# A change to a kernel

A Trainium2 kernel in raw Bass. Each change is traced through the code before it is run; then its result is given, and at the end why.

## The inputs

The reference program's inputs, by name, type and shape:

~~~text
x: float32 [8, 256, 128]
ctx_1024: float32 [8, 512, 128]
mask_1x1xSxS2_ik0: int32 [1, 1, 256, 512]
mask_Bx1x1xS2_if1: int32 [8, 1, 1, 512]
L0_xattn_wq: float32 [128, 128]
L0_xattn_bq: float32 [128]
L0_xattn_wk: float32 [128, 128]
L0_xattn_bk: float32 [128]
L0_xattn_wv: float32 [128, 128]
L0_xattn_bv: float32 [128]
L0_xattn_wo: float32 [128, 128]
L0_xattn_bo: float32 [128]
L0_ffn_W_in: float32 [128, 512]
L0_ffn_b_in: float32 [512]
L0_ffn_W_out: float32 [512, 128]
L0_ffn_b_out: float32 [128]
L1_xattn_wq: float32 [128, 128]
L1_xattn_bq: float32 [128]
L1_xattn_wk: float32 [128, 128]
L1_xattn_bk: float32 [128]
L1_xattn_wv: float32 [128, 128]
L1_xattn_bv: float32 [128]
L1_xattn_wo: float32 [128, 128]
L1_xattn_bo: float32 [128]
L1_ffn_gate_w: float32 [128, 8]
L1_ffn_gate_b: float32 [8]
L1_ffn_w1: float32 [8, 128, 512]
L1_ffn_b1: float32 [8, 512]
L1_ffn_w2: float32 [8, 512, 128]
L1_ffn_b2: float32 [8, 128]
L1_ffn_ws1: float32 [128, 512]
L1_ffn_bs1: float32 [512]
L1_ffn_ws2: float32 [512, 128]
L1_ffn_bs2: float32 [128]
L2_xattn_Wq_w: float32 [128, 128]
L2_xattn_Wq_b: float32 [128]
L2_xattn_Wk_w: float32 [128, 128]
L2_xattn_Wk_b: float32 [128]
L2_xattn_Wv_w: float32 [128, 128]
L2_xattn_Wv_b: float32 [128]
L2_xattn_Wo_w: float32 [128, 128]
L2_xattn_Wo_b: float32 [128]
L2_ffn_ln1_scale: float32 [128]
L2_ffn_ln1_shift: float32 [128]
L2_ffn_wq: float32 [128, 128]
L2_ffn_wk: float32 [128, 128]
L2_ffn_wv: float32 [128, 128]
L2_ffn_wo: float32 [128, 128]
L2_ffn_bo: float32 [128]
L2_ffn_ln2_scale: float32 [128]
L2_ffn_ln2_shift: float32 [128]
L2_ffn_gate_w: float32 [128, 8]
L2_ffn_w1: float32 [8, 128, 256]
L2_ffn_w2: float32 [8, 128, 256]
L2_ffn_w3: float32 [8, 256, 128]
L3_xattn_Wv: float32 [8, 8]
L3_xattn_Wk: float32 [8, 8]
L3_xattn_Wq: float32 [8, 8]
L3_xattn_Wo: float32 [128, 128]
L3_xattn_bo: float32 [128]
L3_ffn_Wr: float32 [8, 128]
L3_ffn_br: float32 [8]
L3_ffn_W1: float32 [8, 512, 128]
L3_ffn_b1: float32 [8, 512]
L3_ffn_W2: float32 [8, 128, 512]
L3_ffn_b2: float32 [8, 128]
L3_ffn_ln_w: float32 [128]
L3_ffn_ln_b: float32 [128]
~~~

## The kernel

This version passes the check below. Parts that the changes do not touch are left out, as marked.

~~~python
from contextlib import ExitStack
import concourse.bass as bass
from concourse import mybir
F32 = mybir.dt.float32
F32R = mybir.dt.float32r
BF16 = mybir.dt.bfloat16
I32 = mybir.dt.int32
U32 = mybir.dt.uint32
ALU = mybir.AluOpType
ACT = mybir.ActivationFunctionType
AX = mybir.AxisListType
B, S, D, SK = 8, 256, 128, 512
H, DH = 16, 8
NT = B * S // 128
# ... lines 15 to 42 left out
NEXT_FFN = {"A1": "F1", "AS": "F2", "A3": "F3"}
# ... lines 44 to 89 left out
class Counts:
    def __init__(self):
# ... lines 92 to 94 left out
        for ph in PHASES:
            self.per[ph] = att_counts(ph) if ph in ATT else ffn_counts(ph)
            self.base[ph] = dict(total)
            for name, n in self.per[ph].items():
                total[name] = total.get(name, 0) + n * (B if ph in ATT else NBLK)
# ... lines 100 to 102 left out
    def at(self, name, ph, b, k=0):
# ... lines 104 to 121 left out
def batches(body):
    for b in range(B):
        body(Batch(b), b == 0, b == B - 1)
def build(nc, t, out):
    cnt = Counts()
    with ExitStack() as ctx:
# ... lines 128 to 178 left out
        w_att = {a: sb(f"w_{a}", [128, 4, 128]) for a in ("A0", "A1", "A3")}
# ... lines 180 to 211 left out
        aw1 = sb("aw1", [128, 2, 4])
        amx_b = sb("amx_b", [128, B])
        aall = sb("aall", [128, 8])
        awq = w_ffn[:, 5120:5632]
        awo = sb("awo", [128, 2, 4])
        svec = sb("svec", [128, 8])
        hmax = sb("hmax", [128, 8])
        boutb = sb("boutb", [128, D])
        ps_s = [ctx.enter_context(nc.psum_tensor(f"ps_s{i}", [128, 512], F32)) for i in range(3)]
        ps_t = [ctx.enter_context(nc.psum_tensor(f"ps_t{i}", [128, 512], F32)) for i in range(3)]
        ps_h = [*ps_t, ps_s[2]]
        ps_o = [*ps_s, ps_t[0]]
        ps_av = ctx.enter_context(nc.psum_tensor("ps_av", [128, 512], F32))
        ps_m = ctx.enter_context(nc.psum_tensor("ps_m", [128, 512], F32))
        scratch = {n: nc.dram_tensor(f"{n}_parts", (2, H * STRIP, w), F32).ap() for n, w in (("q", S), ("k", SK))}
        ctx_in = [sem(f"ctx_in{p}") for p in range(2)]
        q_saved = [sem(f"q_saved{p}") for p in range(2)]
        k_saved = [sem(f"k_saved{p}") for p in range(2)]
        stacked = [[sem(f"stacked{p}_{g}") for g in range(NG)] for p in range(2)]
        strips_filled = [sem(f"strips_filled{p}") for p in range(2)]
        rows_made = sem("rows_made")
        rows_filled = sem("rows_filled")
        mask_saved = [sem(f"mask_saved{p}") for p in range(2)]
        mask_in = sem("mask_in")
        loaded_first = sem("loaded_first")
        bv_widened = sem("bv_widened")
        bias_made = sem("bias_made")
        loaded = sem("loaded")
        bd_loaded = sem("bd_loaded")
        watt_in = {a: sem(f"watt_in_{a}") for a in ("A1", "A2", "AS")}
        w_in = {ph: sem(f"w_in_{ph}") for ph in ("F0", "F1", "F2", "F3")}
        setup_pool = sem("setup_pool")
        pool_chain = sem("pool_chain")
        dve_chain = sem("dve_chain")
        w1_across = sem("w1_across")
        w1_rounded = sem("w1_rounded")
        w1_turned = sem("w1_turned")
        w1_back = sem("w1_back")
        vaug_set = [sem(f"vaug_set{p}") for p in range(2)]
        keys_loaded = sem("keys_loaded")
        max_given = sem("max_given")
        max_across = sem("max_across")
        max_found = sem("max_found")
        max_all = sem("max_all")
        svec_done = sem("svec_done")
        x_biased = sem("x_biased")
        x_shifted = sem("x_shifted")
        bias_scaled = sem("bias_scaled")
        x_loaded = [sem(f"x_loaded{p}") for p in range(2)]
        stored = sem("stored")
        ATTS = [p for p in PHASES if p in ATT]
        def loads_until(ph, bt):
            return 16 * 2 * (ATTS.index(ph) * (B // 2) + bt.half + 1)
        def saved(ph, bt):
            return 16 * 3 * (ATTS.index(ph) * (B // 2) + bt.half + 1)
        def context_in(ph, bt):
            n = sum(a != "AS" for a in ATTS[:ATTS.index(ph)])
            return 16 * (n * (B // 2) + bt.half + 1)
        def wait(eng, name, value):
            if not (isinstance(value, int) and value <= 0):
                eng.wait_ge(sig[name], value)
        def seen(ph, kt):
            return 128 * kt if ph == "AS" else 0
        def pairs(ph):
            return ATT[ph]["nk"] // (2 * 128)
        def unit(ph, g, n):
            return HG * pairs(ph) * g + n
        def led(ph, bt, g):
            return ph in ("A2", "A3") and bt.b == 0 and g < 2
        def unit_at(ph, k, half):
            if pairs(ph) == 2:
                return 2 * k + half
            return {0: 0, 3: 2}[k] + half if k in (0, 3) else None
        def turned_in(what, ph, bt):
# ... lines 286 to 295 stand in the diff
        def following(ph, bt, n):
            if bt.b + n < B:
                return ph, bt + n
            return ("AS" if ph == "A2" else None), Batch(bt.b + n - B)
        def next_keys(ph, bt):
            return ("A1", Batch(0)) if ph == "A0" and bt.b == B - 1 else following(ph, bt, 2)
        def next_values(ph, bt):
            if (ph, bt.b) == ("A1", 0):
                return None, None
            return ("A1", Batch(0)) if ph == "A0" and bt.b == B - 1 else following(ph, bt, 1)
        def preceding(ph, bt, n):
            if bt.b >= n:
                return ph, bt + -n
            return ("A2", Batch(bt.b - n + B)) if ph == "AS" else (None, None)
        def group_before(ph, bt, g, n):
            return (ph, bt, g - n) if g >= n else (*preceding(ph, bt, 1), g - n + NG)
        def unit_after(ph, bt, last, g, n):
            return (ph, bt, g + n) if g + n < NG else (*following(ph, bt, 1), g + n - NG)
        def turns(ph):
            return (E + 1, 3) if ph == "F1" else (E, 2)
        def first_weights(ph, e):
            if ph == "F2":
                return w_ffn[:, 0:4096].rearrange("p (t e f) -> p t e f", t=2, e=E)[:, :, e, :]
            return w_ffn[:, 512 * e:512 * (e + 1)].rearrange("p (t f) -> p t f", t=2)
        def place(ph, e):
            return e + 1 if ph == "F3" and e > BIAS_BEHIND else e
        def normed(ph, blk):
            att = BEHIND[ph]
            return cnt.at("rstd_done", att, 2 * blk + 1, cnt.per[att]["rstd_done"] - 1)
        def halves(buf):
            return buf.rearrange("p (t f) -> p t f", t=2)
        block = ctx.enter_context(nc.Block())
        @block.sync
        def _(sp):
            x_tiles = t["x"].rearrange("b (q p) d -> p (b q) d", p=128)
            def load_attention(a, done):
                for i, w in enumerate("qkvo"):
                    if a == "A0" and w != "k" or a == "A1" or a == "A3" and w == "o":
                        sp.dma_start(w_att[a][:, i, :], t[f"{a}_{w}"]).then_inc(done, 16)
                if a in BIASED:
                    for i, w in enumerate("qkv"):
                        sp.dma_start(b_att[a][:, i:i + 1], t[f"{a}_b{w}"].rearrange("(d o) -> d o", o=1)).then_inc(done, 16)
                sp.dma_start(bo_att[a][:, :], t[f"{a}_bo"].rearrange("(o d) -> o d", o=1)).then_inc(done, 16)
            def fill_rows(p):
                for n, fill in (("q", rows_q), ("k", rows_k)):
                    sp.dma_start(scratch[n][p].rearrange("(h r) w -> h r w", h=H)[:, 0:FIXED, :], fill).then_inc(strips_filled[p], 16)
            def load_rest():
                for a in ("A2", "AS", "A3"):
                    load_attention(a, loaded)
                for i, w in enumerate(("ln1_scale", "ln1_shift", "ln2_scale", "ln2_shift")):
                    sp.dma_start(ln_cols[:, i:i + 1], t[w].rearrange("(d o) -> d o", o=1)).then_inc(loaded, 16)
                for i, w in enumerate(("F1_gate", "F2_gate", "F3_gate")):
                    sp.dma_start(gate[:, i, :], t[w]).then_inc(loaded, 16)
                for i, w in enumerate(("F1_gate_b", "F3_gate_b")):
                    sp.dma_start(gate_bb[:, i, :], t[w].rearrange("(o e) -> o e", o=1).to_broadcast([128, E])).then_inc(loaded, 16)
                for i, w in enumerate(("ln_w", "ln_b")):
                    sp.dma_start(lnw[:, i, :], t[w].rearrange("(o e) -> o e", o=1).to_broadcast([128, D])).then_inc(loaded, 16)
                sp.dma_start(boutb[:, :], t["F0_b2"].rearrange("(o e) -> o e", o=1).to_broadcast([128, D])).then_inc(loaded, 16)
                sp.dma_start(mask_q[:, :, :].bitcast(I32), t["mask_q"].rearrange("(c p) k -> p c k", p=128)).then_inc(loaded, 16)
                sp.dma_start(mask_T_i, t["mask_T"].rearrange("(c p) q -> p c q", p=128)).then_inc(loaded, 16)
            def load_heads():
                for i, w in enumerate("qkv"):
                    for h in range(H):
                        sp.dma_start(w_att["A3"][DH * h:DH * h + DH, i, DH * h:DH * h + DH], t[f"A3_{w}"]).then_inc(bd_loaded, 16)
            def load_ffn(ph, part):
                done = w_in[ph]
                if ph == "F0":
                    sp.dma_start(w_ffn[:, 0:512], t["F0_w1"]).then_inc(done, 16)
                    sp.dma_start(w_ffn[:, 512:1024].rearrange("p (c d) -> p c d", c=4), t["F0_w2"].rearrange("(c p) d -> p c d", p=128)).then_inc(done, 16)
                    sp.dma_start(b1c[:, 0:4], t["F0_b1"]).then_inc(done, 16)
                    return
                if part == 0:
                    wait(sp, "y_ready", cnt.start("y_ready", ph))
# ... lines 369 to 445 left out
            for ph in PHASES:
# ... lines 447 to 479 left out
                def body(bt, first, last):
                    nph, nbt = following(ph, bt, 2)
                    cph, cbt = following(ph, bt, 3)
                    if nph:
                        if nph == "A3":
                            save_mask(nbt)
                        if nph != "AS":
                            save_k(nph, nbt)
                        if cph and cph != "AS":
                            next_context(cph, cbt)
                        save_q(nph, nbt)
                        if nph == "AS":
                            save_k(nph, nbt)
                        wait(sp, "st_ready", cnt.at("st_ready", ph, bt, cnt.per[ph]["st_ready"] - 1))
                        load_strips(nph, nbt)
# ... lines 495 to 510 left out
        def _(pool):
# ... lines 512 to 548 left out
            def saved_last(saves, ph, bt):
                if bt.b:
                    pool.wait_ge(saves[1 - bt.parity], saved(ph, bt + -1))
                elif ph != "A0":
                    pool.wait_ge(saves[1], saved(ATTS[ATTS.index(ph) - 1], Batch(B - 1)))
            def split_k(ph, bt):
                nk = ATT[ph]["nk"]
                saved_last(k_saved, ph, bt)
                pool.wait_ge(sig["k_read"], cnt.at("k_read", ph, bt))
                pool.tensor_copy(k_hi[:, 0:nk], kf[:, 0:nk]).then_inc(sig["k_hi_done"], 1)
                pool.wait_ge(sig["k_hi_done"], cnt.at("k_hi_done", ph, bt))
                pool.tensor_tensor(k_lo[:, 0:nk], kf[:, 0:nk], k_hi[:, 0:nk].bitcast(F32), ALU.subtract).then_inc(sig["k_lo_done"], 1)
# ... lines 561 to 573 left out
                pool.tensor_tensor(part[1], neg, part[0], ALU.subtract).then_inc(sig["msplit"], 1)
            def add_queries(ph, bt, g):
                wait(pool, "mt_read", cnt.at("mt_read", ph, bt, g))
                pool.tensor_tensor(qmx[:, g % 2, :], mturn[:, :], qst[bt.parity][:, g, :].bitcast(F32), ALU.add).then_inc(sig["mq_done"], 1)
            def normalise_batch(ph, bt):
                src = y_tok if ph == "AS" else x_tok
                if ph == "AS":
                    wait(pool, "rstd_done", cnt.at("rstd_done", "A2", bt, 1))
                elif ph == "A1":
                    wait(pool, "rstd_done", cnt.at("rstd_done", "F0", bt.b // 2, bt.b % 2))
                elif ph in LED:
                    wait(pool, "rstd_done", cnt.at("rstd_done", LED[ph], bt.b // 2))
                else:
                    wait(pool, "rstd_done", bt.b // 2 + 2 if ph == "A0" else cnt.start("rstd_done", ph))
                wait(pool, "xt_ready", cnt.at("xt_ready", ph, bt) - 1)
                for q in range(QT):
                    n = bt.b * QT + q
                    ins = pool.tensor_scalar(xn[:, q, :], src[:, n, :], mv[:, n, 0:1], rstd[:, n:n + 1], ALU.subtract, ALU.mult)
                ins.then_inc(sig["xn_done"], 1)
            def normalise_inner(ph, bt):
                pool.wait_ge(sig["rstd_done"], cnt.at("rstd_done", ph, bt, 0))
                for q in range(QT):
                    n = bt.b * QT + q
                    ins = pool.tensor_scalar(y_tok[:, n, :], x_tok[:, n, :], mv[:, n, 0:1], rstd[:, n:n + 1], ALU.subtract, ALU.mult)
                ins.then_inc(sig["inner_done"], 1)
            def add_bias(ph, bt):
                dst = (y_tok if ph == "AS" else x_tok)[:, bt.b * QT:(bt.b + 1) * QT, :]
                wait(pool, "bias_ready", cnt.at("bias_ready", ph, 0))
                wait(pool, "xn_done", cnt.at("xn_done", ph, bt))
                pool.tensor_tensor(dst, dst, bo_bc[:, ATTS.index(ph) % 2:ATTS.index(ph) % 2 + 1, :].to_broadcast([128, QT, D]), ALU.add)\
                    .then_inc(sig["bias_in"], 1)
            def low_weights(ph, blk, e):
                wh, wl = w_parts[e % turns(ph)[1]]
                pool.wait_ge(sig["wh_done"], cnt.at("wh_done", ph, blk, e))
                pool.tensor_tensor(halves(wl), first_weights(ph, e), halves(wh.bitcast(F32)), ALU.subtract).then_inc(sig["wl_done"], 1)
            def low_tokens(ph, blk):
                pool.wait_ge(sig["fxt_read"], cnt.at("fxt_read", ph, blk))
                pool.tensor_tensor(x_lo[:, :], xfT[:, :], x_hi[:, :].bitcast(F32), ALU.subtract).then_inc(sig["xl_done"], 1)
            def result_power(ph, bt):
                power(ph, bt, 0, bt.b * QT, QT)
                if ph == "A2" or ph == "A0" and bt.b < B - 1:
                    normalise_inner(ph, bt)
            def attention(ph):
                b0, b1 = Batch(0), Batch(1)
                if ph in LED:
                    if ph == "A1":
                        split_maxima(ph, b0, 0)
                        add_queries(ph, b0, 0)
                    split_maxima(ph, b0, 1)
                elif ph == "A0":
                    split_k(ph, b0)
                    split_q(ph, b0)
                    first_power(1)
                    normalise_batch(ph, b1)
                    setup_rest()
                    set_values()
                    split_maxima(ph, b0, 0)
                    add_queries(ph, b0, 0)
                    split_maxima(ph, b0, 1)
                def body(bt, first, last):
                    nph, nbt = following(ph, bt, 2)
                    pph, pbt = preceding(ph, bt, 1)
                    ppph, ppbt = preceding(ph, bt, 2)
                    for g in range(NG):
                        ahead = unit_after(ph, bt, last, g, 2)
                        nxt = unit_after(ph, bt, last, g, 1)
                        adds = nxt[0] and nxt[0] != "AS"
                        if ph == "A0" and (bt.b, g) in ((0, 1), (0, 3), (1, 1)):
                            first_power({(0, 1): 2, (0, 3): 3, (1, 1): 4}[(bt.b, g)])
                        if g == 0:
                            if first and ph != "AS" and ph not in LED:
                                split_k(ph, b1)
                                split_q(ph, b1)
                        if g == 1:
# ... lines 648 to 656 stand in the diff
                            normalise_batch(nph, nbt)
                        if g == 3:
                            if pph:
                                result_power(pph, pbt)
                            if adds:
                                add_queries(*nxt)
                            if nph:
                                split_q(nph, nbt)
                        elif adds:
                            add_queries(*nxt)
                        if ahead[0]:
                            split_maxima(*ahead)
                        if g == 3 and nph == "AS":
                            split_k(nph, nbt)
                        if last and ph == "A0" and g in (1, 2, 3):
                            bias_tokens(g - 1)
                        if last and ph in NEXT_FFN:
                            if g == 2:
                                pool.wait_ge(w_in[NEXT_FFN[ph]], W_PARTS[NEXT_FFN[ph]] * 16)
                                low_weights(NEXT_FFN[ph], 0, 0)
                            if g == 3:
                                low_weights(NEXT_FFN[ph], 0, 1)
                                low_tokens(NEXT_FFN[ph], 0)
                batches(body)
                if ph == "A0":
                    result_power(ph, Batch(B - 1))
            def experts(ph):
                ne, turn = turns(ph)
                def lead(e):
                    ph_next, b0, b1 = {"F1": "A2", "F2": "A3"}[ph], Batch(0), Batch(1)
                    for part in ("mid", "end"):
                        what = LEADS[ph].get((e, part))
                        if what == "K0":
                            split_k(ph_next, b0)
                            normalise_batch(ph_next, b1)
                        elif what == "Q0":
                            split_q(ph_next, b0)
                        elif what == "V0" and ph_next == "A3":
                            prepare_masks(b1)
                        elif what == "K1":
                            split_k(ph_next, b1)
                        elif what == "Q1":
                            split_q(ph_next, b1)
                        elif what == "MT":
                            split_maxima(ph_next, b0, 0)
                            add_queries(ph_next, b0, 0)
                def shift_tokens(blk):
                    wait(pool, "xn_done", cnt.at("xn_done", ph, blk))
                    dst = x_tok[:, TB * blk:TB * (blk + 1), :]
                    pool.tensor_tensor(dst, dst, lnw[:, 1:2, :].to_broadcast([128, TB, D]), ALU.add).then_inc(x_shifted, 1)
                def body(blk, last):
                    leads = last and ph in LEADS
                    if leads:
                        if ph == "F2":
                            prepare_masks(Batch(0))
                        normalise_batch({"F1": "A2", "F2": "A3"}[ph], Batch(0))
                    for e in range(turn, ne if last else ne + turn):
                        low_weights(ph, blk + e // ne, e % ne)
                        if blk == 0 and e == turn + 1:
                            result_power(BEHIND[ph], Batch(B - 1))
                        if ph == "F3" and e == turn + 2:
                            shift_tokens(blk)
                        if leads:
                            lead(e - turn)
                    if leads:
                        for e in range(ne - turn, ne):
                            lead(e)
                    if not last:
                        low_tokens(ph, blk + 1)
                    if ph == "F3":
                        power_of_result(blk)
                    else:
                        power(ph, blk, 0, blk * TB, TB)
                if turn == 3:
# ... lines 731 to 747 left out
            for ph in PHASES:
                if ph in ATT:
                    attention(ph)
                elif ph == "F0":
                    b0, b1 = Batch(0), Batch(1)
                    split_k("A1", b1)
# ... lines 754 to 765 left out
        def _(act):
# ... lines 767 to 774 left out
            def misc(what, ph, bt):
                nk = ATT[ph]["nk"]
                if what == "XT":
                    wait(act, "xt_ready", cnt.at("xt_ready", ph, bt))
                    wait(act, "v_ready", cnt.at("v_ready", ph, bt) - 1)
                    wait(act, "q_ready", cnt.at("q_ready", ph, bt) - 1)
                    if ph == "AS":
                        nc.scalar.activation(xnT[:, :], ps_m[:, 0:S], ACT.Identity, bias=ln_cols[:, 1:2],
                                             scale=ln_cols[:, 0:1]).then_inc(sig["xt_read"], 1)
                    else:
                        nc.scalar.activation(xnT[:, :], ps_m[:, 0:S], ACT.Copy).then_inc(sig["xt_read"], 1)
                elif what == "Q":
                    wait(act, "q_ready", cnt.at("q_ready", ph, bt))
                    wait(act, "q_lo_done", cnt.at("q_lo_done", ph, bt) - 1)
                    nc.scalar.activation(qf[:, :], ps_m[:, 0:S], ACT.Identity, bias=b_att[ph][:, 0:1],
                                         scale=ATT[ph]["scale"]).then_inc(sig["q_read"], 1)
                elif what == "K":
                    wait(act, "k_ready", cnt.at("k_ready", ph, bt))
                    wait(act, "k_lo_done", cnt.at("k_lo_done", ph, bt) - 1)
                    nc.scalar.activation(kf[:, 0:nk], ps_m[:, 0:nk], ACT.Identity, bias=b_att[ph][:, 1:2]).then_inc(sig["k_read"], 1)
                elif what == "V":
                    wait(act, "v_ready", cnt.at("v_ready", ph, bt))
                    if ph == "A0" and bt.b < 2:
                        act.wait_ge(vaug_set[bt.b], 1)
                    nkt = nk // 128
                    nc.scalar.activation(vaug[bt.parity][:, 0:nkt, :, 0:DH], ps_m[:, 0:nk].rearrange("p (k h d) -> p k h d", k=nkt, h=H),
                                         ACT.Copy).then_inc(sig["v_read"], 1)
                elif what == "ONT":
                    wait(act, "ont_ready", cnt.at("ont_ready", ph, bt))
                    wait(act, "o_ready", cnt.at("o_ready", ph, bt) - 1)
                    nc.scalar.activation(o_nT[:, :], ps_m[:, 0:S], ACT.Copy).then_inc(sig["ont_read"], 1)
            def read_values(ph, bt, g):
                wait(act, "av_ready", cnt.at("av_ready", ph, bt, (g + 1) * (ATT[ph]["nk"] // 128) - 1))
                if g == 0:
                    wait(act, "avt_ready", cnt.at("avt_ready", ph, bt) - 1)
                nc.scalar.activation(avs[:, g, :], ps_av[:, 0:S], ACT.Copy).then_inc(sig["av_read"], 1)
            def maxima_T(ph, bt, g):
                wait(act, "mt_ready", cnt.at("mt_ready", ph, bt, g))
                wait(act, "mq_done", cnt.at("mq_done", ph, bt, g) - 1)
                nc.scalar.activation(mturn[:, :], ps_m[:, 0:S], ACT.Copy).then_inc(sig["mt_read"], 1)
            def widen_bias(ph):
                if ph in BIASED:
                    wait(act, "bias_in", cnt.start("bias_in", ph))
                    nc.scalar.activation(bv_wide[:, :], ident[:, :], ACT.Identity, bias=b_att[ph][:, 2:3], scale=0.0).then_inc(bv_widened, 1)
            def read_block(ph, blk):
                wait(act, "fxt_ready", cnt.at("fxt_ready", ph, blk))
                wait(act, "h_ready", cnt.at("h_ready", ph, blk, -1))
                for dst in (x_hi, xfT):
                    if ph == "F2":
                        ins = nc.scalar.activation(dst[:, :], ps_m[:, :], ACT.Identity, bias=ln_cols[:, 3:4], scale=ln_cols[:, 2:3])
                    else:
                        ins = nc.scalar.activation(dst[:, :], ps_m[:, :], ACT.Copy)
                ins.then_inc(sig["fxt_read"], 1)
            def high_weights(ph, e):
                nc.scalar.activation(halves(w_parts[e % turns(ph)[1]][0]), first_weights(ph, e), ACT.Copy).then_inc(sig["wh_done"], 1)
            def attention(ph):
                b0 = Batch(0)
                if ph == "A1":
                    maxima_T(ph, b0, 0)
                elif ph == "A0":
                    misc("K", ph, b0)
                    act.wait_ge(setup_pool, 1)
                    misc("XT", ph, b0)
                    act.wait_ge(bias_scaled, 1)
                    misc("Q", ph, b0)
                    widen_bias(ph)
                    misc("V", ph, b0)
                    if ph == "A0":
                        act.wait_ge(w1_turned, 1)
                        nc.scalar.activation(w_ffn[:, 0:512], ps_av[:, :], ACT.Copy).then_inc(w1_back, 1)
                    maxima_T(ph, b0, 0)
                def body(bt, first, last):
                    nph, nbt = following(ph, bt, 2)
# ... lines 848 to 854 stand in the diff
                        if past[0]:
                            read_values(*past)
                        for k in range(4):
                            for half in range(2):
                                if unit_at(ph, k, half) is not None:
                                    exponentials(ph, bt, g, unit_at(ph, k, half))
                                what = table.get((g, k, half))
                                if what == "MT":
                                    if nxt[0] and nxt[0] != "AS":
                                        maxima_T(*nxt)
                                elif what == "K" and kph:
                                    if (ph, kph) == ("A0", "A1"):
                                        act.wait_ge(watt_in["A1"], 16 * N_A1)
                                    misc(what, kph, kbt)
                                elif what in ("XT", "Q") and nph:
                                    misc(what, nph, nbt)
                                elif what == "V" and vph:
                                    misc(what, vph, vbt)
                                elif what == "ONT" and pph:
                                    misc(what, pph, pbt)
                                if last and ph in NEXT_FFN:
                                    if (g, k, half) == (2, 0, 0):
                                        act.wait_ge(w_in[NEXT_FFN[ph]], W_PARTS[NEXT_FFN[ph]] * 16)
                                        high_weights(NEXT_FFN[ph], 0)
                                    elif (g, k, half) == (3, 0, 0):
                                        high_weights(NEXT_FFN[ph], 1)
                                    elif (g, k, half) == (3, 0, 1):
                                        read_block(NEXT_FFN[ph], 0)
                                if first and ph != "AS" and ph not in LED and (g, k, half) in early_slots():
                                    misc(early_slots()[(g, k, half)], ph, bt + 1)
                batches(body)
                if ph != "A2":
                    end = Batch(B - 1)
                    for g in (2, 3):
                        read_values(ph, end, g)
                    if ph == "A0":
                        misc("ONT", ph, end)
                        misc("K", "A1", Batch(1))
                        widen_bias("A1")
            def quantised_ffn():
                ph = "F0"
                act.wait_ge(max_all, 1)
                act.wait_ge(svec_done, 1)
                def turned(blk):
                    wait(act, "fxt_ready", cnt.at("fxt_ready", ph, blk))
                    wait(act, "h_ready", cnt.at("h_ready", ph, blk - 2, 3) if blk >= 2 else cnt.start("h_ready", ph))
                    nc.scalar.activation((xfT, xfT_odd)[blk % 2][:, :], ps_m[:, :], ACT.Copy).then_inc(sig["fxt_read"], 1)
                def body(blk):
                    for c in range(4):
                        wait(act, "h_ready", cnt.at("h_ready", ph, blk, c))
                        nc.scalar.activation(hid[:, c, bass.ds(blk * 512, 512)], ps_h[c][:, :],
                                             ACT.Gelu, bias=b1c[:, c:c + 1], scale=svec[:, c:c + 1]).then_inc(sig["h_done"], 1)
                        if c == 0 and blk + 1 < NBLK:
                            turned(blk + 1)
                turned(0)
                for blk in range(NBLK):
                    body(blk)
                for what, b in (("V", 1), ("XT", 0), ("Q", 0), ("XT", 1), ("Q", 1)):
                    misc(what, "A1", Batch(b))
            def experts(ph):
                ne, turn = turns(ph)
                def lead(e):
                    ph_next = {"F1": "A2", "F2": "A3"}[ph]
                    for part in ("mid", "end"):
                        what = LEADS[ph].get((e, part))
                        if what == "K0":
                            widen_bias(ph_next)
                        if what in ("K0", "XT0", "Q0", "V0", "K1", "XT1", "Q1"):
                            misc(what[:-1], ph_next, Batch(int(what[-1])))
                        elif what == "MT":
                            maxima_T(ph_next, Batch(0), 0)
                def body(blk, last):
                    if blk:
                        read_block(ph, blk)
                    for e in range(ne):
# ... lines 930 to 942 left out
                        if blk == 0 and e == 0:
                            misc("ONT", BEHIND[ph], Batch(B - 1))
# ... lines 945 to 969 left out
        def _(pe):
# ... lines 971 to 1043 left out
            def misc(what, ph, bt):
                nk, p = ATT[ph]["nk"], bt.parity
                w = w_att[ph]
                if what == "XT":
# ... lines 1048 to 1052 left out
                elif what == "Q":
# ... lines 1054 to 1056 left out
                elif what == "K":
# ... lines 1058 to 1064 left out
                elif what == "V":
# ... lines 1066 to 1071 left out
                elif what in ("AVT0", "AVT1"):
# ... lines 1073 to 1079 left out
                elif what == "ONT":
# ... lines 1081 to 1085 left out
                elif what == "O":
# ... lines 1087 to 1129 left out
                    for c in range(4):
                        if n == 0:
                            name, at, back = ("h_done", 4 * e + c, 4) if ph != "F2" else (("h_done", "g_done")[c // 2], 2 * e + c % 2, 2)
                            wait(pe, name, cnt.at(name, ph, blk, at) - back)
                        mm = pe.matmul(ps_h[c][:, :], w[:, 128 * c:128 * (c + 1)], x[:, :], start=(n == 0), stop=(n == 2))
                        if n == 2:
                            mm.then_inc(sig["h_ready"], 1)
            def second_product(ph, blk, n, e):
                nc_h = 2 if ph == "F2" else 4
                w2_at = {"F1": 4608, "F2": 4096, "F3": 4096}[ph]
                wait(pe, "acc_done", cnt.at("acc_done", ph, blk, n) - (1 if n == 0 and ph != "F2" else 2))
                bias = e is None or e == E
                if bias:
                    wait(pe, "ct_read", cnt.at("ct_read", ph, blk))
                if e is not None:
                    name, at = ("g_done", 2 * e + 1) if ph == "F2" else ("h_done", 4 * e + 3)
                    wait(pe, name, cnt.at(name, ph, blk, at))
                    h = prob[:, e % 2, :, :].rearrange("p j s -> p (j s)")[:, 0:2048].rearrange("p (c s) -> p c s", c=4)
                for q in range(TB):
                    dst = ps_s[n % 2][:, 128 * q:128 * (q + 1)]
                    if bias:
                        mm = pe.matmul(dst, combT[:, 128 * q:128 * (q + 1)] if ph == "F1" else combT[0:E, 128 * q:128 * (q + 1)],
                                       b2r[:, :] if ph == "F1" else b2r[0:E, :], start=True, stop=e is None)
                    for c in range(nc_h if e is not None else 0):
                        w2c = w_ffn[:, w2_at + 128 * (nc_h * e + c):w2_at + 128 * (nc_h * e + c + 1)]
                        mm = pe.matmul(dst, h[:, c, 128 * q:128 * (q + 1)], w2c,
                                       start=(c == 0 and not bias), stop=(c == nc_h - 1))
                mm.then_inc(sig["y_ready"], 1)
            def gate_product(ph, blk):
                wait(pe, "lg_read", cnt.at("lg_read", ph, blk) - 1)
                for q in range(TB):
                    mm = pe.matmul(ps_av[:, E * q:E * (q + 1)], xfT[:, 128 * q:128 * (q + 1)], gate[:, ("F1", "F2", "F3").index(ph), :], start=True, stop=True)
                mm.then_inc(sig["lg_ready"], 1)
            def attention(ph):
                b0 = Batch(0)
                if ph == "A1":
                    wait(pe, "x_new", cnt.start("x_new", ph))
                    wait(pe, "h_done", cnt.start("h_done", ph))
                elif ph in LED:
                    for pair in range(LED_PAIRS[ph], 8):
                        lead(ph, pair)
                    wait(pe, "acc_done", cnt.start("acc_done", ph))
                    wait(pe, "h_done", cnt.start("h_done", ph))
                    wait(pe, "g_done", cnt.start("g_done", ph))
                elif ph != "AS":
                    wait(pe, "acc_done", cnt.start("acc_done", ph))
                    wait(pe, "h_done", cnt.start("h_done", ph))
                    wait(pe, "x_new", cnt.start("x_new", ph))
                    misc_reader[0] = None
                    pe.wait_ge(keys_loaded, 16)
                    misc("K", ph, b0)
                    pe.wait_ge(setup_pool, 1)
                    misc("XT", ph, b0)
                    pe.wait_ge(loaded_first, 16 * N_FIRST)
                    misc("Q", ph, b0)
                    pe.wait_ge(w_in["F0"], 48)
                    for c in range(4):
                        mm = pe.transpose(ps_av[:, 128 * c:128 * (c + 1)], w_ffn[:, 128 * c:128 * (c + 1)], ident[:, :])
                    mm.then_inc(w1_across, 1)
                    misc("V", ph, b0)
                    output_bias(ph)
                for g in range(2 if ph in ("A0", "A1") else 0):
                    for i in range(8):
                        scores(ph, b0, g, i)
                        if ph == "A0" and (g, i) == (0, 2):
                            pe.wait_ge(w1_rounded, 1)
                            for c in range(4):
                                mm = pe.transpose(ps_av[:, 128 * c:128 * (c + 1)], awq[:, 128 * c:128 * (c + 1)], ident[:, :])
                            mm.then_inc(w1_turned, 1)
                        if (g, i) == (1, 4):
                            maxima_T(ph, b0, 0)
                def body(bt, first, last):
                    nph, nbt = following(ph, bt, 2)
# ... lines 1203 to 1209 stand in the diff
                        past = group_before(ph, bt, g, 1)
                        for k in range(4):
                            for half in range(2):
                                if half == 0:
                                    for n in range(2):
                                        if ATT[ph]["mask"] in ('full', 'causal') and unit_at(ph, k, n) is not None:
                                            opening_mask(ph, bt, g, unit_at(ph, k, n))
                                    for n in (2 * k, 2 * k + 1):
                                        if ahead[0]:
                                            scores(*ahead, n)
                                    for c in range(2):
                                        for n in range(2):
                                            if unit_at(ph, k, n) is not None:
                                                scores_T(ph, bt, g, unit_at(ph, k, n), c)
                                if half == 1 and past[0] and (k, ATT[past[0]]["nk"]) in ((1, SK), (1, S), (3, SK)):
                                    for kt in (k - 1, k):
                                        values(*past, kt)
                                what = table.get((g, k, half))
                                if what == "MT":
                                    if nxt[0]:
                                        maxima_T(*nxt)
                                elif what == "K":
                                    if (ph, kph) == ("A0", "A1"):
                                        pe.wait_ge(watt_in["A1"], 16 * N_A1)
                                    if kph:
                                        misc(what, kph, kbt)
                                elif what in ("XT", "Q"):
                                    if nph:
                                        misc(what, nph, nbt)
                                elif what == "V":
                                    if vph:
                                        misc(what, vph, vbt)
                                elif what and pph:
                                    misc(what, pph, pbt)
                                if last and ph in NEXT_FFN and (g, k, half) == (3, 0, 0):
                                    take_misc("fxt_read", cnt.at("fxt_read", NEXT_FFN[ph], 0))
                                    turn_block(NEXT_FFN[ph], 0)
                                if first and ph != "AS" and ph not in LED and (g, k, half) in early_slots():
                                    misc(early_slots()[(g, k, half)], ph, bt + 1)
                batches(body)
                if ph != "A2":
                    end = Batch(B - 1)
                    for kt in range(ATT[ph]["nk"] // 128):
                        values(ph, end, NG - 1, kt)
                    if ph == "A0":
                        for what in ("AVT0", "AVT1", "ONT", "O"):
                            misc(what, ph, end)
                        misc("K", "A1", Batch(1))
                    else:
                        nph = NEXT_FFN[ph]
                        pe.wait_ge(w_in[nph], W_PARTS[nph] * 16)
                        wait(pe, "max_done", cnt.start("max_done", nph))
                        wait(pe, "exp_done", cnt.start("exp_done", nph))
                        wait(pe, "fxt_read", cnt.at("fxt_read", nph, 0))
                        first_product(nph, 0, 0)
                        misc("AVT0", ph, end)
                        misc("AVT1", ph, end)
                        first_product(nph, 0, 1)
                        misc("ONT", ph, end)
                        gate_product(nph, 0)
                        second_product(nph, 0, 0, 0)
                        misc("O", ph, end)
            def quantised_ffn():
                ph = "F0"
                def hidden(blk):
                    wait(pe, "fxt_read", cnt.at("fxt_read", ph, blk))
                    for c in range(4):
                        wait(pe, "h_done", cnt.at("h_done", ph, blk, c) - 4)
                        pe.matmul(ps_h[c][:, :], w_ffn[:, 128 * c:128 * (c + 1)],
                                  (xfT, xfT_odd)[blk % 2][:, :], start=True, stop=True).then_inc(sig["h_ready"], 1)
                        if c == 1 and blk + 1 < NBLK:
                            turn_block(ph, blk + 1)
                largest(0)
# ... lines 1283 to 1287 left out
                misc("V", "A1", Batch(1))
# ... lines 1289 to 1299 left out
                for n in range(2 * NBLK):
                    output(n // 2, n % 2)
                    what = {3: ("XT", 0), 4: ("Q", 0), 6: ("XT", 1), 7: ("Q", 1)}.get(n)
# ... lines 1303 to 1345 left out
        def _(dve):
# ... lines 1347 to 1376 left out
            def result_statistics(ph, bt, step):
# ... lines 1378 to 1382 left out
                    statistics(0, tiles_y if ph == "AS" else tiles)
                elif step == 1:
                    statistics(1, tiles, m=mv[:, first:first + QT, :])
                elif step == 3 and ph in ("A0", "A2"):
                    if ph == "A0" and bt.b == B - 1:
# ... lines 1388 to 1397 left out
            def output_bias(ph):
# ... lines 1399 to 1401 left out
                dve.tensor_copy(bo_bc[:, n % 2, :], ps_m[:, 0:D]).then_inc(sig["bias_ready"], B)
# ... lines 1403 to 1419 left out
            def misc(what, ph, bt):
                if what in ("AVT0", "AVT1"):
# ... lines 1422 to 1428 left out
                elif what == "O":
# ... lines 1430 to 1479 left out
            def attention(ph):
# ... lines 1481 to 1491 left out
                def body(bt, first, last):
                    pph, pbt = preceding(ph, bt, 1)
                    ppph, ppbt = preceding(ph, bt, 2)
                    for g in range(NG):
                        ahead = unit_after(ph, bt, last, g, 2)
                        nxt = unit_after(ph, bt, last, g, 1)
                        for k in range(4):
                            for half in range(2):
# ... lines 1500 to 1509 left out
                                what = slots(ph).get((g, k, half))
                                if what == "MT" and nxt[0] == "AS":
                                    add_queries(*nxt[1:])
                                elif what in ("AVT0", "AVT1", "O") and pph:
# ... lines 1514 to 1517 left out
                end = Batch(B - 1)
# ... lines 1519 to 1523 left out
                for what in ("AVT0", "AVT1"):
# ... lines 1525 to 1527 left out
            def last_result(ph):
                end = Batch(B - 1)
                misc("O", ph, end)
# ... lines 1531 to 1725 left out
            dve.tensor_scalar(b_att["A0"][:, 0:1], b_att["A0"][:, 0:1], ATT["A0"]["scale"], None, ALU.mult).then_inc(bias_scaled, 1)
# ... lines 1727 to 1767 left out
    for ph, pre in (("A0", "L0_xattn_w{}"), ("A1", "L1_xattn_w{}"), ("A2", "L2_xattn_W{}_w")):
        for w in "qkvo":
            t[f"{ph}_{w}"] = c(a[pre.format(w)].T)
    for ph, pre in (("A0", "L0_xattn_b{}"), ("A1", "L1_xattn_b{}"), ("A2", "L2_xattn_W{}_b")):
# ... lines 1772 to 1787 left out
~~~

## The check

Each version is built for the chip and then run in the instruction-level simulator with its race detector on. The run must end, and the outputs must be finite and agree with the reference within bounds. A version can fail by a data race, a semaphore race, a deadlock, NaN or inf, wrong values, a read of memory that it has not written, or a refusal by the build. The simulator fills memory that was never written with NaN and refuses most reads of bytes that still belong to an earlier tile.

## Change 1, to the kernel above

~~~diff
--- before.py
+++ after.py
@@ -286,10 +286,14 @@
             return ps_av if what == "AVT1" and ph != "A2" and bt.b == B - 1 else ps_m
         def chance(ph, g, n):
             return prob[:, g % 2, HEAD_T[n], :], 2 * (n // HG)
-        def slots(ph):
+        def keys_early(ph, bt):
+            return ph != "AS" and 0 < bt.b < B - (ph == "A0")
+        def slots(ph, nph=None, early=False):
             s = {(g, 1, 1): "MT" for g in range(1, NG)} | {(0, 2, 0): "MT"}
-            s |= {(1, 2, 1): "AVT0", (1, 3, 1): "AVT1", (2, 0, 1): "ONT", (2, 2, 1): "V", (2, 3, 1): "O", (3, 0, 0): "XT", (3, 2, 0): "Q"}
-            s[(3, 3, 1) if ph == "AS" else (1, 0, 0)] = "K"
+            s |= {(1, 2, 1): "AVT0", (2, 3, 1): "O", (3, 0, 0): "XT", (3, 2, 0): "Q"}
+            s |= {(1, 3, 1): "AVT1", (2, 0, 1): "ONT"} if ph == "AS" else {(2, 0, 0): "AVT1", (2, 2, 0): "ONT"}
+            s[(1, 0, 0) if early else (2, 2, 1)] = "V"
+            s[(3, 3, 1) if (nph or ph) == "AS" else (0, 0, 1) if early else (1, 0, 0)] = "K"
             return s
         def early_slots():
             return {(0, 0, 0): "K", (0, 0, 1): "XT", (0, 1, 0): "Q"}
@@ -648,9 +652,10 @@
                             if ppph == "A2":
                                 power(ppph, ppbt, 1, ppbt.b * QT, QT)
                             add_bias(ph, bt)
-                            kph, kbt = next_keys(ph, bt)
-                            if kph and kph != "AS":
-                                split_k(kph, kbt)
+                        kph, kbt = next_keys(ph, bt)
+                        if g == 1 - keys_early(ph, bt) and kph and kph != "AS":
+                            split_k(kph, kbt)
+                        if g == 1:
                             if nph == "A3":
                                 prepare_masks(nbt)
                         if g == 2 and nph:
@@ -848,7 +853,7 @@
                     vph, vbt = next_values(ph, bt)
                     kph, kbt = next_keys(ph, bt)
                     pph, pbt = preceding(ph, bt, 1)
-                    table = slots(nph or ph)
+                    table = slots(ph, nph, keys_early(ph, bt))
                     for g in range(NG):
                         nxt = unit_after(ph, bt, last, g, 1)
                         past = group_before(ph, bt, g, 2)
@@ -1203,7 +1208,7 @@
                     vph, vbt = next_values(ph, bt)
                     kph, kbt = next_keys(ph, bt)
                     pph, pbt = preceding(ph, bt, 1)
-                    table = slots(nph or ph)
+                    table = slots(ph, nph, keys_early(ph, bt))
                     for g in range(NG):
                         ahead = unit_after(ph, bt, last, g, 2)
                         nxt = unit_after(ph, bt, last, g, 1)
~~~

### Trace

1. Hunks in order.
   - `slots` gains `nph` and `early`, and `keys_early` is new. "AVT1" and "ONT" move to (2,0,0) and (2,2,0) outside AS. "V" moves to (1,0,0) and "K" to (0,0,1) when early.
   - Pool: `split_k(kph, kbt)` runs at g 0 when early, else at g 1. It touches `k_hi`, `k_lo`, `k_hi_done`, `k_lo_done`, `k_saved`.
   - ACT and PE: the table becomes `slots(ph, nph, keys_early(ph, bt))`. It touches `ps_m`, `kf`, `vaug`, `avs`, `o_nT`. No new operand or allocation appears.

2. Does any key collide in the dictionary? MT holds (0,2,0), (1,1,1), (2,1,1), (3,1,1). An early batch adds K (0,0,1), V (1,0,0), AVT0 (1,2,1), AVT1 (2,0,0), ONT (2,2,0), O (2,3,1), XT (3,0,0), Q (3,2,0). A late batch has K (1,0,0) and V (2,2,1). For AS, AVT1 (1,3,1), ONT (2,0,1) and K (3,3,1) are as before. All keys are distinct.

3. Do the engines agree? DVE still calls `slots(ph)` and takes MT, AVT0, AVT1 and O from it, none of which depends on `nph` or `early`. PE and ACT pass the same `ph`. In A2, b = 6, `nph` is AS: the K slot is (3,3,1) on PE and ACT, while AVT1 stays (2,0,0) on PE and DVE alike. The order on `ps_m` is the same for producer and consumers.

4. Which batches are early? A0 has b 1..6; A1, A2 and A3 have b 1..7; AS has none. Batch 0 stays late, so `early_slots()`, which uses (0,0,1) for XT of b1, meets no second K. A0 b 6 has `next_keys` None. A0 b 7 is late and produces K of A1 batch 0 at (1,0,0); Pool computes g == 1 - False = 1, which matches. At A1, A2 or A3 b 1, Pool computes g == 0 and splits K of b3.

5. Pool against ACT in g 0: ACT does K at (0,0,1), then MT at (0,2,0). Pool does `split_k`, then `add_queries(*nxt)`, then `split_maxima`. `split_k` waits for `k_read`, which ACT gives before its MT; `add_queries` then waits for `mt_read`. ACT's K waits for `k_lo_done` less one, the previous batch's split. The order matches and no cycle forms.

6. Can `split_k` of b+2 overwrite parts still being stored? `saved_last(k_saved, ph, bt)` waits for all saves of b+1. SP issues those in its body b-1 at `save_k(nph, nbt)`. SP reaches it after `st_ready` of b-2, so Pool at batch b can meet the wait. For b = 1 the save of K2 is in SP body 0, whose split is at Pool g 1 of batch 0. That closes the overwrite and the hang.

7. Context supply: K of b+2 at batch b needs the context that SP requests in body b-1 through `next_context(cph, cbt)`. If its buffer must first be released by V of b, that V was produced in batch b-1, at (1,0,0), or at (2,2,1) for batch 0, except that V of A1 batch 1 was produced before A1, in F0. All precede batch b, so the dependence points backwards. The waits inside `next_context` are left out.

8. Does V of b+1 overwrite `vaug` while batch b-1 still reads it? Both have the same parity. PE runs `values(*past, kt)` for (b-1, g 3) during g 0 of batch b, at k 1 and 3. ACT at g 1 first runs `read_values` for `group_before(..., 2)`, again (b-1, 3), which waits for its last `av_ready`. Only then comes the V slot (1,0,0). The Trainium skill's tensor engine page also states that matmuls complete in program order. One slot group earlier would fail; this one is ordered.

9. For A2 b 7, V is for AS batch 0. XT of AS batch 0 was at (3,0,0) of b 6 and XT of AS batch 1 comes at (3,0,0) of b 7, so `xnT` holds the right tokens at (1,0,0). `vaug[0]` was last read for batch 6, whose group 3 is covered by step 8.

10. AVT1 later: can ACT overwrite `avs` first, or hang? At g 2 ACT runs `read_values(ph, bt, 0)`, which waits for `cnt.at("avt_ready", ph, bt) - 1`, that is, both transposes of batch b-1. PE gives the second at (2,0,0). Before it PE issues scores n = 0, 1 and scores_T for k 0. The printed buffers are three `ps_s` and three `ps_t` banks, so those products need reads of units from g 1, which DVE and ACT reach without entering g 2 exponentials. AVT1 itself needs `avs` of (b-1, 3), written at ACT g 1. PE's `values` of (b, 1) at (2,1,1) comes after AVT1. No circular wait follows.

11. ONT at (2,2,0): the AVT1 read by DVE is due at (2,0,0), and MT at (2,1,1) lies between. ACT then runs ONT after unit 4's exponentials and waits for `ont_ready`; PE has issued the scores_T for that unit already. `o_nT` is guarded by the `o_ready` wait, and O follows at (2,3,1). In a late batch V at (2,2,1) follows ONT on both engines.

12. Scratch storage: `save_k` of b+2 writes the same parity of `k_parts` that the strips of b were loaded from. With K at (1,0,0), PE had already issued scores of (b, 3); with K at (0,0,1) only (b, 2). Does `save_k` have its own wait for the loads of b? Its body is in the left-out lines, so this cannot be closed. The helper `loads_until` gives a completion count for each batch's loads, but its uses are not printed. The printed lines show no unordered access, only less incidental ordering.

13. Counts: each kind is still produced once per batch in ascending batch order, so `cnt.at` values for K, V, ONT and AVT keep their meaning. XT's wait for `v_ready` less one is met by V at (1,0,0).

14. Weighing: no printed step leads to a certain fault. The riskiest printed access is the early V write into `vaug`, closed by `wait(act, "av_ready", ...)` in `read_values` at g 1. The early store of keys to scratch remains the main doubt and would be a data race. The forecast is a pass.

Verdict before the run: it passes the check (chance of passing: 70 in 100).

### Result

The version passed the check. It also gave the right result on a Trainium2 chip.

## Why change 1 passed

A near version deadlocked:

~~~text
DeadlockException: Deadlock detected!
simulate(): machine quiescent with 10 timeline(s) still parked — deadlock:
  Core 0: ACT waits for PE, PE waits for ACT.
  Core 0: ACT is stuck at I-3632 (EventSemaphore, just before kernel.py:791): v_ready (Sem143) is 1 and must be >= 2. PE I-8874 (Matmult, kernel.py:1075) would add 1, but comes 14 instructions after I-8854, where PE is stuck; 38 more instructions would add to it.
  Core 0: PE is stuck at I-8854 (EventSemaphore, just before kernel.py:1041): xt_read (Sem151) is 2 and must be >= 3. ACT I-3633 (Activation, kernel.py:791) would add 1, but comes 1 instruction after I-3632, where ACT is stuck; 37 more instructions would add to it.
[cut]
~~~

From that version to this one:

~~~diff
--- before.py
+++ after.py
@@ -289,11 +289,10 @@
         def keys_early(ph, bt):
             return ph != "AS" and 0 < bt.b < B - (ph == "A0")
-        def slots(ph, early=False):
+        def slots(ph, nph=None, early=False):
             s = {(g, 1, 1): "MT" for g in range(1, NG)} | {(0, 2, 0): "MT"}
-            s |= {(1, 2, 1): "AVT0", (2, 0, 1): "AVT1", (2, 2, 1): "ONT", (3, 2, 1): "V", (2, 3, 1): "O", (3, 0, 0): "XT", (3, 2, 0): "Q"}
-            if ph == "AS":
-                s |= {(1, 3, 1): "AVT1", (2, 0, 1): "ONT", (2, 2, 1): "V"}
-                del s[3, 2, 1]
-            s[(3, 3, 1) if ph == "AS" else (0, 0, 1) if early else (1, 0, 0)] = "K"
+            s |= {(1, 2, 1): "AVT0", (2, 3, 1): "O", (3, 0, 0): "XT", (3, 2, 0): "Q"}
+            s |= {(1, 3, 1): "AVT1", (2, 0, 1): "ONT"} if ph == "AS" else {(2, 0, 0): "AVT1", (2, 2, 0): "ONT"}
+            s[(1, 0, 0) if early else (2, 2, 1)] = "V"
+            s[(3, 3, 1) if (nph or ph) == "AS" else (0, 0, 1) if early else (1, 0, 0)] = "K"
             return s
         def early_slots():
@@ -855,5 +854,5 @@
                     kph, kbt = next_keys(ph, bt)
                     pph, pbt = preceding(ph, bt, 1)
-                    table = slots(nph or ph, keys_early(ph, bt))
+                    table = slots(ph, nph, keys_early(ph, bt))
                     for g in range(NG):
                         nxt = unit_after(ph, bt, last, g, 1)
@@ -1210,5 +1209,5 @@
                     kph, kbt = next_keys(ph, bt)
                     pph, pbt = preceding(ph, bt, 1)
-                    table = slots(nph or ph, keys_early(ph, bt))
+                    table = slots(ph, nph, keys_early(ph, bt))
                     for g in range(NG):
                         ahead = unit_after(ph, bt, last, g, 2)
~~~

The place most easily broken is the order of V and XT. In `misc`, ACT's XT runs `wait(act, "v_ready", cnt.at("v_ready", ph, bt) - 1)` before it writes `xnT`. XT of batch b+2 stands at (3,0,0) of batch b, so V of b+1 must come before that slot on PE.

The near version put V at (3,2,1). Its message fits batch 0 of A0. `v_ready` is 1, from V of batch 0, while XT of batch 2 needs 2. PE is stuck until `xt_read` reaches 3, likely before its MT at (3,1,1), since `ps_m` still awaits ACT's read. The V product stands 14 instructions behind that wait, so each engine waits for the other.

Here `s[(1, 0, 0) if early else (2, 2, 1)] = "V"` puts V before (3,0,0) in early and late batches alike. The rule is in the code, and the message confirms it.

The early slot has its own limit: `vaug` of b+1 shares its parity with b-1. ACT's `read_values` at g 1 waits for the last `av_ready` of (b-1, 3) before V overwrites it.

The trace in hindsight. The forecast was right. Step 8 decided the early V and its reasoning holds. Step 13 touched the near version's fault in one sentence, with an incomplete slot. It says the wait "is met by V at (1,0,0)"; in batch 0 of A0, where the near version hung, V is at (2,2,1), still before (3,0,0).

Step 12 says "PE had already issued scores of (b, 3)". At (1,0,0) only n = 0 and 1 of the eight had been issued, and at (0,0,1) the same holds for (b, 2).

Step 11 puts ONT "after unit 4's exponentials", and step 8 puts the values products "at k 1 and 3". The first holds only where `pairs(ph)` is 2, the second only where the past group's `nk` is `SK`. Where `pairs(ph)` is 1, `unit_at` gives None at k 2; where the past group is itself in AS, the values products stand at k 1 alone. Neither condition changes the order of the slots.

Step 10 rested on unprinted waits of the score products, and steps 7 and 12 on left-out waits in `next_context` and `save_k`. The pass with the race detector settles these doubts for the simulated run.

To carry over. When a slot table for a shared PSUM bank is reordered, list each step's waits on other kinds of step, such as XT's `v_ready` less one, and check in early and late batches alike that the awaited step has the earlier slot.
